# A change to a kernel

A Trainium2 kernel in raw Bass. Each change is traced through the code before it is run; then its result is given, and at the end why.

## The inputs

The reference program's inputs, by name, type and shape:

~~~text
x: float32 [6250, 128]
src: int32 [106250]
dst: int32 [106250]
edge_attr_128: float32 [106250, 128]
L0_gnn_phm_rule: float32 [4, 4, 4]
L0_gnn_W: float32 [4, 32, 32]
L0_gnn_bias: float32 [128]
L0_gnn_beta: float32 []
L1_gnn_W: float32 [128, 128]
L1_gnn_a: float32 [64]
~~~

## The kernel

This version passes the check below. Parts that the changes do not touch are left out, as marked.

~~~python
import concourse.bass as bass
from concourse import mybir
from contextlib import ExitStack
F32 = mybir.dt.float32
BF16 = mybir.dt.bfloat16
I32 = mybir.dt.int32
ALU = mybir.AluOpType
ACT = mybir.ActivationFunctionType
P = 128
def sweep(eng, count, unroll, stages, reach=2, until=None):
    def static_step(s):
        for lag, stage in stages:
            if 0 <= s - lag < count:
                stage(s - lag, (s - lag) % unroll, (s - lag) // unroll)
    turns = (count - 1) // unroll
    first = -(-(max(lag for lag, _ in stages) + reach) // unroll)
    for s in range(first * unroll):
        static_step(s)
    with eng.Fori(first, turns) as i:
        for u in range(unroll):
            for lag, stage in stages:
                stage(i * unroll + (u - lag), (u - lag) % unroll, i if u >= lag else i - 1)
    for s in range(turns * unroll, until or count + max(lag for lag, _ in stages)):
        static_step(s)
def straight(count, stages):
    for s in range(count + max(lag for lag, _ in stages)):
        for lag, stage in stages:
            if 0 <= s - lag < count:
                stage(s - lag)
def apart(eng):
    eng.nop(nofuse=True)
def later(item, n):
    return not isinstance(item, int) or item >= n
def gnn_kernel(nc, x_in, src_in, dst_in, ea_in, rule_in, w0_in, bias_in, beta_in, w1_in, a_in, out):
    N, D = x_in.shape
    E = src_in.shape[0]
    PH = rule_in.shape[0]
    DB = D // PH
    HD = a_in.shape[0] // 2
    H = D // HD
    GB = 4
    GE = GB * P
    RING = 8
    NG = -(-E // (GE * RING)) * RING
    NB = NG * GB
    CT = -(-NB // P)
    FULL = E // P
    NT = -(-N // P)
    LAST = N - (NT - 1) * P
    NBAT = -(-NT // GB)
    TW = D + 2 * H
    IN_BANK = 3
    BIG = 2.0 ** 126
    NOWHERE = -100000
    EPS = 1e-5
    WIN = GE
    HALF = RING // 2
    OFF = 512
    WXB = 4
    DVE_SLOTS = (1, 3)
    WGT = 4
    HRING = 4
    assert NT % GB == 1 and (NBAT - 1) % WXB == 0 and WGT == WXB and NG % RING == 0
    ctx = ExitStack()
    with ctx:
        def sb(name, shape, dt=F32):
            return ctx.enter_context(nc.sbuf_tensor(name, shape, dt))
        def sem(name):
            return ctx.enter_context(nc.semaphore(name))
        def sems(name, n):
            return [sem(f"{name}{i}") for i in range(n)]
        h_dram = nc.dram_tensor("h_dram", [N, D], F32, kind="Internal").ap()
        wx_dram = nc.dram_tensor("wx_dram", [N + WIN, TW], F32, kind="Internal").ap()
        flag_dram = nc.dram_tensor("flag_dram", [NB * P + P], BF16, kind="Internal").ap()
        blk_dram = nc.dram_tensor("blk_dram", [2, CT * P], I32, kind="Internal").ap()
        ident = sb("ident", [P, P])
        beta_ident = sb("beta_ident", [P, P])
        iota_i = sb("iota_i", [P, P], I32)
        iota_f = sb("iota_f", [P, P])
# ... lines 80 to 82 left out
        head_pick = sb("head_pick", [P, H])
        neg_ident = sb("neg_ident", [P, P])
        junk = sb("junk", [1, 1])
        zero_row = sb("zero_row", [1, WIN], BF16)
        beta = sb("beta", [P, 1])
        bias_all = sb("bias_all", [P, D])
# ... lines 89 to 119 left out
        FIN = 4
        pos = sb("pos", [P, 2, GE])
        elu_e = sb("elu_e", [P, 2, GE])
        fin = sb("fin", [P, 2, GE])
        def over(buffer):
            flat = buffer[:, :, :] if len(buffer.shape) == 3 else buffer[:, :, :, :].rearrange("p a b c -> p a (b c)")
            return flat.rearrange("p a b -> p (a b)")[:, 0:CT * P].rearrange("p (t e) -> p t e", e=P)
        acc = sb("acc", [P, 2, N + WIN])
        msg = sb("msg", [P, RING, GB, TW])
        meta_g = sb("meta_g", [P, RING, 2 * GB], I32)
        flags = sb("flags", [P, 2, HALF * GE + 1], BF16)
        window = sb("window", [P, RING, GB, H])
        seg_max = sb("seg_max", [P, 2, GE])
        diff = sb("diff", [P, 2, GE])
        drop = sb("drop", [P, RING])
        scale = sb("scale", [P, RING])
        carried = sb("carried", [P, 2])
        wgt = sb("wgt", [P, WGT, GB, D])
        prod = sb("prod", [P, 2, GB, D])
        onehot = sb("onehot", [P, RING, GB, P])
        onehotT = sb("onehotT", [P, 2, GE])
        log_rows = msg[:, :, :, :].rearrange("p r b t -> p (r b t)")
        res = onehot[:, 0:FIN, :, :].rearrange("p s b d -> p s (b d)")
        above = wgt[:, :, :, :].rearrange("p s b d -> p s (b d)")
        logit_v = sb("logit_v", [P, GB * H])
        logit = sb("logit", [P, WGT, GB * H])
        logit_d = sb("logit_d", [P, 2, GB * H])
        dst_i, prev_i, src_i = (over(b).bitcast(I32) for b in (pos, elu_e, fin))
        dst_f, src_f, start_f = (over(b) for b in (aggT, hT, seg_max))
        sums = ctx.enter_context(nc.psum_tensor("sums", [P, 2, 2, WIN], F32))
        row_psum = sums[:, 1, 0, :]
        wgt_psum = sums[:, 1, 1, :]
        head_wgt = sums[:, 1, 0, 0:GB * H]
        head_run = sums[0:H, 1, 1, :]
        banks = ctx.enter_context(nc.psum_tensor("banks", [P, 4, GE], F32))
        bank = [banks[:, i, :] for i in range(4)]
        own_sums, spare_sums = sums[:, 0, :, :], banks[:, 0:2, :]
        iota_psum = bank[3][:, 0:P]
        LDX = 5
        const_ready = sem("const_ready")
        self_pool = sem("self_pool")
        pads_in = sem("pads_in")
        edges_in = sem("edges_in")
        weights_in = sem("weights_in")
        x_loaded = sems("x_loaded", LDX)
        node_pad = sem("node_pad")
        setup_dve = sem("setup_dve")
        base_found = sem("base_found")
        key_rows = sem("key_rows")
        dst_rows = sem("dst_rows")
        src_rows = sem("src_rows")
        table_T = sem("table_T")
        table_out = sem("table_out")
        flags_made = sem("flags_made")
        blk_made = sem("blk_made")
        tables_stored = sem("tables_stored")
        blk_loaded = sem("blk_loaded")
        a_made = sem("a_made")
        aug_psum = sem("aug_psum")
        aug_ready = sem("aug_ready")
        phm_ready = sem("phm_ready")
        beta_ready = sem("beta_ready")
        measured = sem("measured")
        normed = sem("normed")
# ... lines 184 to 214 left out
        def layer_sems(k):
            return dict(
# ... lines 217 to 223 left out
                headed=sem(f"headed{k}"),
                added=sem(f"added{k}"),
                scanned=sem(f"scanned{k}"),
                dropped=sem(f"dropped{k}"),
                shifted=sem(f"shifted{k}"),
                unturned=sem(f"unturned{k}"),
                weighed=sem(f"weighed{k}"),
                onehots=sem(f"onehots{k}"),
                onehotsT=sem(f"onehotsT{k}"),
                spread=sem(f"spread{k}"),
# ... lines 234 to 241 left out
        L0, L1 = layer_sems(0), layer_sems(1)
        NE_DMA = 9
        W_DMA = 3 + 2 * PH + H
        self_res = sem("self_res")
        packed_ready = sem("packed_ready")
        def sweep_edges(eng, stages, until=None):
            sweep(eng, NG, RING, stages, reach=RING, until=until)
        def extent(b):
            return (1, LAST) if b == NBAT - 1 else (GB, P)
        def last(stage, back, **where):
            g = NG - 1 - back
            stage(g, g % RING, g // RING, **where)
        block = ctx.enter_context(nc.Block())
        def offsets(eng, g):
            word = eng.value_load(packed[0:1, bass.ds(g, 1)], min_val=0, max_val=(WIN - P) * (1 + OFF + OFF * OFF))
            parts = (word % OFF, word // OFF % OFF, word // (OFF * OFF))
            return [0] + [nc.s_assert_within(eng.snap(x), 0, WIN - P, skip_runtime_bounds_check_because=
                                             "9 bits each, made by a min with WIN - P") for x in parts]
        @block.sync
        def _(sp):
            def rows(flat, lo, n):
                return flat[lo:lo + n * P].rearrange("(c e) -> c e", e=P)
# ... lines 264 to 312 left out
            def store_h(b, u, use):
                sp.wait_ge(ln0_h[u], use + 1)
                if isinstance(b, int) and b == NBAT - 1:
                    sp.dma_start(h_dram[b * GE:N, :], wgt[0:LAST, u, 0, :]).then_inc(h_stored[u], 16)
                else:
                    sp.dma_start(h_dram[bass.ds(b * GE, GE), :].rearrange("(t p) d -> p t d", p=P),
                                 wgt[:, u, :, :]).then_inc(h_stored[u], 16)
            sweep(sp, NBAT, WXB, [(0, store_h)])
            def load_lists(g, s, use, k):
                half = slice(s, s + HALF)
                if later(g, RING):
                    sp.wait_ge(k["onehots"], g - (RING - HALF))
                    apart(sp)
                    if k is L0:
# ... lines 327 to 334 left out
            def load_flags(g, s, k, rows):
                if later(g, RING):
                    sp.wait_ge(k["dropped"], g - (RING - HALF))
                    apart(sp)
                run = flag_dram[bass.ds(g * GE, HALF * GE + 1)].rearrange("(a e) -> a e", a=1)
                sp.dma_start(flags[0:rows, s // HALF, :], run.to_broadcast([rows, HALF * GE + 1])
                             ).then_inc(k["flagged"][s // HALF], 16)
            def load0(g, s, use):
# ... lines 343 to 346 left out
                if isinstance(g, int) and (g + 1) * GE > E:
# ... lines 348 to 353 left out
                    if rest > 0:
                        sp.dma_start(msg[0:rest, s, whole, 0:D], ea_in[E - rest:E, :]).then_inc(L0["loaded"][s], 16)
                else:
                    sp.dma_start(msg[:, s, :, 0:D],
# ... lines 358 to 360 left out
            def flags0(g, s, use):
                if s % HALF == 0:
                    load_flags(g, s, L0, P)
            sp.wait_ge(pads_stored, 16)
            sweep_edges(sp, [(0, load0), (1, flags0)])
            sp.wait_ge(L0["onehots"], NG)
            for q in range(HRING):
                sp.wait_ge(L0["gathered"][q], 64 * (NG // HRING))
            load_lists(0, 0, 0, L1)
            def store_wx(b, u, use):
                sp.wait_ge(mid_wx, b + 1)
                if isinstance(b, int) and b == NBAT - 1:
                    sp.dma_start(wx_dram[b * GE:N, :], msg[0:LAST, u, 0, :]).then_inc(wx_stored[u], 16)
                else:
                    sp.dma_start(wx_dram[bass.ds(b * GE, GE), :].rearrange("(t p) d -> p t d", p=P),
                                 msg[:, u, :, :]).then_inc(wx_stored[u], 16)
            sweep(sp, NBAT, WXB, [(0, store_wx)])
            sp.wait_ge(packed_ready, 1)
            def load1(g, s, use):
                if s % HALF == 0 and later(g, 1):
                    load_lists(g, s, use, L1)
                if isinstance(g, int) and g == 0:
                    for u in range(WXB):
                        sp.wait_ge(wx_stored[u], 16 * ((NBAT - 1 - u) // WXB + 1))
                if later(g, RING):
                    sp.wait_ge(L1["targets"], g - (RING - 1))
                first = sp.value_load(blk_row[0:1, 1, bass.ds(g * GB, 1)], min_val=0, max_val=N - 1)
                offset = offsets(sp, g)
                for b in range(GB):
                    sp.dma_start(window[:, s, b, :], wx_dram[bass.ds(first + offset[b], P), D + H:TW]).then_inc(L1["windowed"][s], 16)
            def flags1(g, s, use):
                if s % HALF == 0:
                    load_flags(g, s, L1, H)
            sweep_edges(sp, [(0, load1), (2, flags1)])
            def store_out(b):
                t, r = extent(b)
                sp.wait_ge(fin_out, b + 1)
                if t == 1:
                    sp.dma_start(out[b * GE:N, :], res[0:r, b % FIN, 0:D]).then_inc(out_stored[b % FIN], 16)
                else:
                    sp.dma_start(out[b * GE:(b + 1) * GE, :].rearrange("(t p) d -> p t d", p=P),
                                 res[:, b % FIN, :].rearrange("p (t d) -> p t d", d=D)).then_inc(out_stored[b % FIN], 16)
# ... lines 403 to 405 left out
        def loads0(g):
            if (g + 1) * GE <= E:
                return 1
            left = max(E - g * GE, 0)
            return (left >= P) + (left % P > 0)
        @block.gpsimd
        def _(pool):
# ... lines 413 to 441 left out
            pool.memset(spare[:, :], 1.0).then_inc(self_pool, 1)
            pool.memset(zero_row[:, :], 0.0).then_inc(self_pool, 1)
            pool.memset(msg[:, :, :, :], 0.0).then_inc(self_pool, 1)
            pool.wait_ge(self_pool, 17)
            pool.memset(junk[:, :], 0.0).then_inc(const_ready, 1)
            def batch_numbers(b, u, done):
                n = 1 if isinstance(b, int) and b == NBAT - 1 else GB
                apart(pool)
                pool.tensor_copy(norm_b[:, u, :, 0:n], norm[:, :, bass.ds(b * GB, n)]).then_inc(done, 1)
            def numbers0(b, u, use):
                if later(b, WXB):
                    pool.wait_ge(ln0_h[u], use)
                batch_numbers(b, u, ln0_numbers)
            def residual(b, u, use):
                if u not in DVE_SLOTS:
                    pool.wait_ge(ln0_h[u], use + 1)
                    apart(pool)
                    last = isinstance(b, int) and b == NBAT - 1
                    t = GB if not last else 1
                    tiles = nodes[:, bass.ds(b * GB, t), :] if not last else nodes[:, b * GB:b * GB + 1, :]
                    pool.tensor_tensor(tiles, tiles, wgt[:, u, 0:t, :], ALU.add).then_inc(ln0_sum[u], 1)
            pool.wait_ge(normed, 1)
            sweep(pool, NBAT, WXB, [(0, numbers0), (2, residual)])
            for u in range(WXB):
                pool.wait_ge(h_stored[u], 16 * ((NBAT - 1 - u) // WXB + 1))
            def gather0(g, s, use):
                pool.wait_ge(L0["listed"][s // HALF], 16 * (use + 1))
                if later(g, HRING):
                    pool.wait_ge(L0["lifted"], g - (HRING - 1))
                apart(pool)
                for b in range(GB):
                    pool.indirect_dma_start(hg[:, s % HRING, b, :], None, h_dram,
                                            bass.IndirectOffsetOnAxis(ap=meta_g[:, s, b:b + 1], axis=0)
                                            ).then_inc(L0["gathered"][s % HRING], 16)
# ... lines 476 to 480 left out
            def add_bias(b):
                t = 1 if b == NBAT - 1 else GB
                tiles = nodes[:, b * GB:b * GB + t, :]
                pool.tensor_tensor(tiles, tiles, bias_all[:, :].rearrange("p (a d) -> p a d", a=1).to_broadcast([P, t, D]),
                                   ALU.add).then_inc(bias_added, 1)
            straight(NBAT, [(0, add_bias)])
            def near0(b):
                w = LAST if b == NBAT - 1 else GE
                seed = ring_h[:, b % HRING, 0:w]
                pool.wait_ge(mid_seed, b + 1)
                if b >= 2:
                    pool.wait_ge(mid_lifted, b - 1)
                pool.tensor_tensor(diff[:, b % 2, 0:w], acc[:, 1, b * GE:b * GE + w], seed, ALU.mult).then_inc(mid_near, 1)
                pool.wait_ge(mid_near, b + 1)
                pool.tensor_tensor(seed, acc[:, 0, b * GE:b * GE + w], seed, ALU.mult).then_inc(mid_quot, 1)
            straight(NBAT, [(0, near0)])
            def gather1(g, s, use):
                pool.wait_ge(L1["listed"][s // HALF], 16 * (use + 1))
                if later(g, RING):
                    pool.wait_ge(L1["multiplied"], g - (RING - 1))
                apart(pool)
                for b in range(GB):
                    pool.indirect_dma_start(msg[:, s, b, :], None, wx_dram,
                                            bass.IndirectOffsetOnAxis(ap=meta_g[:, s, b:b + 1], axis=0)
                                            ).then_inc(L1["gathered"][s], 16)
            for u in range(WXB):
                pool.wait_ge(wx_stored[u], 16 * ((NBAT - 1 - u) // WXB + 1))
            sweep_edges(pool, [(0, gather1)])
            def residual_sum(b):
                if b % 2:
                    pool.wait_ge(fin_above, b // 2 + 1)
                    tiles = above[:, b % FIN, :].rearrange("p (t d) -> p t d", d=D)
                    pool.tensor_tensor(tiles, tiles, nodes[:, b * GB:(b + 1) * GB, :], ALU.add).then_inc(fin_sum, 1)
            straight(NBAT, [(0, residual_sum)])
        @block.scalar
        def _(act):
            def h0(b, u, use):
                if u not in DVE_SLOTS:
                    act.wait_ge(ln0_numbers, b + 1)
                    if later(b, WXB):
                        act.wait_ge(h_stored[u], 16 * use)
                        act.wait_ge(ln0_sum[u], use)
                    apart(act)
                    for t in range(1 if isinstance(b, int) and b == NBAT - 1 else GB):
                        ins = act.activation(wgt[:, u, t, :], nodes[:, bass.ds(b * GB + t, 1), :].rearrange("p a d -> p (a d)"),
                                             ACT.Relu, bias=norm_b[:, u, 1, t:t + 1], scale=norm_b[:, u, 0, t:t + 1])
                    ins.then_inc(ln0_h[u], 1)
# ... lines 528 to 537 left out
            def logs(b):
                if b < RING:
                    return onehot[:, b, :, :].rearrange("p b n -> p (b n)")
                return log_rows[:, (b - RING) * GE:(b - RING + 1) * GE]
            def merge(g, s, use, k, read_out, where=own_sums):
                if not (isinstance(g, int) and g == 0):
                    node = act.value_load(blk_row[0:1, 1, bass.ds(g * GB, 1)], min_val=0, max_val=N - 1)
                act.wait_ge(k["summed"], g + 1)
                if isinstance(g, int) and g == 0:
                    if read_out is not None:
                        act.wait_ge(read_out, NBAT)
                    act.activation(acc[:, :, 0:WIN], where, ACT.Copy).then_inc(k["merged"], 1)
                    return
                act.wait_ge(k["factored"], g + 1)
                act.wait_ge(k["merged"], g)
                apart(act)
                act.activation(carried[:, :], acc[:, :, bass.ds(node, 1)].rearrange("p k a -> p (k a)"), ACT.Copy,
                               scale=scale[:, s:s + 1]).then_inc(k["acts"], 1)
                act.wait_ge(k["acts"], g)
                apart(act)
                act.activation(acc[:, 0, bass.ds(node, 1)], where[:, 0, 0:1], ACT.Identity,
                               bias=carried[:, 0:1])
                act.activation(acc[:, 1, bass.ds(node, 1)], where[:, 1, 0:1], ACT.Identity,
                               bias=carried[:, 1:2])
                act.activation(acc[:, :, bass.ds(node + 1, WIN - 1)], where[:, :, 1:WIN], ACT.Copy
                               ).then_inc(k["merged"], 1)
            act.wait_ge(weights_in, 16 * W_DMA)
            act.wait_ge(blk_loaded, 16)
            for u in range(WXB):
                if u not in DVE_SLOTS:
                    act.wait_ge(ln0_sum[u], (NBAT - 1 - u) // WXB + 1)
            def weigh0(g, s, use):
                act.wait_ge(L0["unturned"], g + 1)
                if later(g, WGT):
                    act.wait_ge(L0["summed"], g - (WGT - 1))
                act.activation(wgt[:, s % WGT, :, :], bank[2][:, :].rearrange("p (b d) -> p b d", b=GB), ACT.Exp)
                if later(g, 1):
                    act.wait_ge(L0["multiplied"], g)
                act.activation(wgt_psum, bank[2][:, :], ACT.Exp).then_inc(L0["weighed"], 1)
                act.wait_ge(L0["dropped"], g + 1)
                act.activation(scale[:, s:s + 1], drop[:, s:s + 1], ACT.Exp).then_inc(L0["factored"], 1)
            def merge0(g, s, use):
                merge(g, s, use, L0, None)
            def lift0(g, s, use):
                turn = 2 * use + (s >= HRING)
                act.wait_ge(L0["gathered"][s % HRING], 64 * (turn + 1))
                if later(g, 1):
                    act.wait_ge(L0["added"], g)
                act.activation(row_psum, ring_h[:, s % HRING, :], ACT.Copy).then_inc(L0["lifted"], 1)
            sweep_edges(act, [(5, merge0), (0, lift0), (3, weigh0)], until=NG + 4)
            act.activation(spare[:, :], spare[:, :], ACT.Ln)
            last(merge0, 0)
            act.wait_ge(L0["merged"], NG)
            def log0(b):
                w = LAST if b == NBAT - 1 else GE
                act.activation(logs(b)[:, 0:w], acc[:, 1, b * GE:b * GE + w], ACT.Ln).then_inc(mid_log, 1)
            def seed0(b):
                w = LAST if b == NBAT - 1 else GE
                act.wait_ge(mid_log, b + 1)
                if b >= HRING:
                    act.wait_ge(mid_out, b - HRING + 1)
                act.activation(ring_h[:, b % HRING, 0:w], logs(b)[:, 0:w], ACT.Exp, scale=-1.0).then_inc(mid_seed, 1)
            def lift_near0(b):
                w = LAST if b == NBAT - 1 else GE
                act.wait_ge(mid_near, b + 1)
                if b >= HRING:
                    act.wait_ge(mid_agg, b - HRING + 1)
                act.activation(bank[b % HRING][:, 0:w], diff[:, b % 2, 0:w], ACT.Copy).then_inc(mid_lifted, 1)
            for b in range(HRING):
                log0(b)
            for b in range(HRING):
                seed0(b)
            for b in range(HRING - 1):
                lift_near0(b)
            for b in range(HRING, NBAT):
                log0(b)
            lift_near0(HRING - 1)
# ... lines 615 to 620 left out
            def h1(b):
                if b >= 2:
                    act.wait_ge(mid_hT_psum, b - 1)
                for t in range(1 if b == NBAT - 1 else GB):
                    n = b * GB + t
                    ins = act.activation(hn[:, b % 2, t, :], nodes[:, n, :], ACT.Relu,
                                         bias=norm[:, 1, n:n + 1], scale=norm[:, 0, n:n + 1])
                ins.then_inc(mid_h, 1)
            straight(NBAT, [(0, h1)])
            def weigh1(g, s, use):
                act.wait_ge(L1["shifted"], g + 1)
                if later(g, 1):
                    act.wait_ge(L1["multiplied"], g)
                act.activation(head_wgt, logit_d[:, s % 2, :], ACT.Exp).then_inc(L1["headed"], 1)
                if later(g, WGT):
                    act.wait_ge(L1["summed"], g - (WGT - 1))
                act.activation(wgt[:, s % WGT, :, :].rearrange("p b (h d) -> p (b h) d", h=H),
                               logit_d[:, s % 2, :].rearrange("p (k a) -> p k a", a=1).to_broadcast([P, GB * H, HD]),
                               ACT.Exp).then_inc(L1["weighed"], 1)
                act.activation(scale[:, s:s + 1], bank[3][:, 64 + s:65 + s], ACT.Exp).then_inc(L1["factored"], 1)
            def spread1(g, s, use):
                act.wait_ge(L1["onehotsT"], g + 1)
                if later(g, 2):
                    act.wait_ge(L1["targets"], g - 1)
                act.activation(onehotT[:, s % 2, :], bank[0][:, :], ACT.Copy).then_inc(L1["spread"], 1)
            def merge1(g, s, use, where=own_sums):
                merge(g, s, use, L1, mid_agg, where)
            sweep_edges(act, [(5, weigh1), (1, spread1), (7, merge1)], until=NG + 2)
            last(weigh1, 2)
            last(merge1, 4)
            last(weigh1, 1)
            last(merge1, 3, where=spare_sums)
            last(merge1, 2)
            last(weigh1, 0)
            last(merge1, 1, where=spare_sums)
            last(merge1, 0)
            def elu(b):
                t, r = extent(b)
                y = ring_h[0:r, b % HRING, 0:t * D]
                below = bank[b % HRING][0:r, 0:t * D]
                act.wait_ge(fin_y, b + 1)
                if b % 2:
                    if b >= FIN:
                        act.wait_ge(fin_out, b - FIN + 1)
                    act.activation(above[0:r, b % FIN, 0:t * D], y, ACT.Relu).then_inc(fin_above, 1)
                act.activation(below, y, ACT.Relu, scale=-1.0).then_inc(fin_neg, 1)
                act.wait_ge(fin_neg, b + 1)
                act.activation(below, below, ACT.Exp, scale=-1.0).then_inc(fin_exp, 1)
            straight(NBAT, [(0, elu)])
        @block.vector
        def _(dve):
            dve.memset(nodes[:, NT - 1, :], 0.0).then_inc(node_pad, 1)
            links = [0]
            def link(ins):
                links[0] += 1
                ins.then_inc(setup_dve, 1)
                dve.wait_ge(setup_dve, links[0])
            def statistics(b):
                apart(dve)
                for t in range(1 if isinstance(b, int) and b == NBAT - 1 else GB):
                    ins = dve.bn_stats(stats[:, bass.ds(b * GB + t, 1), :].rearrange("p a k -> p (a k)"),
                                       nodes[:, bass.ds(b * GB + t, 1), :].rearrange("p a d -> p (a d)"))
                ins.then_inc(measured, 1)
# ... lines 684 to 715 left out
            link(dve.tensor_tensor(start_f[:, :, :], dst_i[:, :, :], prev_i[:, :, :], ALU.not_equal))
            dve.tensor_scalar(flag_b[:, :, :], start_f[:, :, :], -BIG, None, ALU.mult).then_inc(flags_made, 1)
            dve.tensor_tensor(dst_f[:, :, :], dst_f[:, :, :], blk_f[:, :, 2:3].to_broadcast([P, CT, P]), ALU.subtract
                              ).then_inc(key_rows, 1)
# ... lines 720 to 727 left out
            def h0(b, u, use):
                if u in DVE_SLOTS:
# ... lines 730 to 742 left out
                    lnx = diff[:, 0, :].rearrange("p (t d) -> p t d", d=D)
                    dve.tensor_scalar(wgt[:, u, :, :], lnx, 0.0, None, ALU.max).then_inc(ln0_h[u], 1)
                    tiles = nodes[:, bass.ds(b * GB, GB), :]
                    dve.scalar_tensor_tensor(tiles, lnx, 0.0, tiles, ALU.max, ALU.add).then_inc(ln0_part, 2)
            sweep(dve, NBAT, WXB, [(0, h0)])
            dve.wait_ge(blk_loaded, 16)
            off_b = blk_row[0:1, 0, :].rearrange("a (g b) -> a g b", b=GB)
            link(dve.tensor_scalar(packed[:, :], off_b[:, :, 3], 9, None, ALU.logical_shift_left))
            link(dve.tensor_tensor(packed[:, :], packed[:, :], off_b[:, :, 2], ALU.bitwise_or))
            link(dve.tensor_scalar(part[:, :], packed[:, :], 9, None, ALU.logical_shift_left))
            dve.tensor_tensor(packed[:, :], part[:, :], off_b[:, :, 1], ALU.bitwise_or).then_inc(packed_ready, 1)
            dve.wait_ge(weights_in, 16 * W_DMA)
# ... lines 755 to 760 left out
            dve.sem_inc(phm_ready, 1)
            dve.tensor_scalar(neg_ident[:, :], ident[:, :], -1.0, None, ALU.mult)
            dve.tensor_scalar(beta_ident[:, :], ident[:, :], beta[:, 0:1], None, ALU.mult).then_inc(beta_ready, 1)
            for j in range(2):
                ins = dve.tensor_scalar(a_heads[:, j * H:(j + 1) * H], head_mask[:, :], a_col[:, j:j + 1], None, ALU.mult)
            ins.then_inc(a_made, 1)
            dve.wait_ge(aug_psum, 1)
            dve.tensor_copy(w1_aug[:, 0:D], bank[0][:, 0:D])
            dve.tensor_copy(w1_aug[:, D:TW], bank[0][:, D:TW]).then_inc(aug_ready, 1)
            def one_hot(g, s, use, k):
                if later(g, RING):
                    dve.wait_ge(k["summed"], g - (RING - 1))
                dve.wait_ge(k["listed"][s // HALF], 16 * (use + 1))
                key = meta_g[:, s, GB:2 * GB].bitcast(F32)
                for b in range(GB):
                    ins = dve.tensor_scalar(onehot[:, s, b, :], iota_f[:, :], key[:, b:b + 1], None, ALU.is_equal)
                ins.then_inc(k["onehots"], 1)
            def segment_max(g, s, use, k, n, data):
                par = s % 2
                run = data if k is L0 else head_run
                run_end = seg_max[0:n, 1 - par, GE - 1:GE]
                lo = s % HALF * GE
                flag = flags[0:n, s // HALF, lo:lo + GE + 1]
# ... lines 784 to 792 left out
                if k is L0 and later(g, 2):
                    dve.wait_ge(L0["unturned"], g - 1)
                dve.tensor_tensor_scan(seg_max[0:n, par, ::-1], flag[:, GE:0:-1], run[:, ::-1], -BIG,
                                       ALU.add, ALU.max).then_inc(k["scanned"], 1)
                dve.wait_ge(k["scanned"], 2 * g + 2)
                if not (isinstance(g, int) and g == 0):
                    if later(g, RING):
                        dve.wait_ge(k["factored"], g - (RING - 1))
                    dve.scalar_tensor_tensor(drop[0:n, s:s + 1], run_end, seg_max[0:n, par, 0:1],
                                             flag[:, 0:1], ALU.subtract, ALU.add).then_inc(k["dropped"], 1)
                else:
                    dve.memset(drop[0:n, s:s + 1], 0.0).then_inc(k["dropped"], 1)
            def add0(g, s, use):
                base = sum(loads0(q) for q in range(s, min(g, NG) if isinstance(g, int) else 0, RING))
                want = 16 * (base + loads0(g)) if isinstance(g, int) else 16 * (use + 1)
                dve.wait_ge(L0["loaded"][s], want)
                apart(dve)
                dve.wait_ge(L0["lifted"], g + 1)
                dve.tensor_tensor(msg[:, s, :, 0:D], msg[:, s, :, 0:D],
                                  row_psum.rearrange("p (b d) -> p b d", b=GB), ALU.add
                                  ).then_inc(L0["added"], 1)
            def maxima0(g, s, use):
                dve.wait_ge(L0["msgT"], g + 1)
                segment_max(g, s, use, L0, P, bank[s % 2][:, :])
            def products0(g, s, use):
                if later(g, 2):
                    dve.wait_ge(L0["summed"], g - 1)
                dve.wait_ge(L0["weighed"], g + 1)
                dve.tensor_tensor(prod[:, s % 2, :, :], wgt_psum.rearrange("p (b d) -> p b d", b=GB), msg[:, s, :, 0:D],
                                  ALU.mult).then_inc(L0["multiplied"], 1)
            def one_hot0(g, s, use):
                if later(g, RING):
                    dve.wait_ge(L0["summed"], g - (RING - 1))
                dve.wait_ge(L0["listed"][s // HALF], 16 * (use + 1))
                key = meta_g[:, s, GB:2 * GB].bitcast(F32).rearrange("p (b a) -> p b a", a=1).to_broadcast([P, GB, P])
                steps = iota_psum.rearrange("p (a n) -> p a n", a=1).to_broadcast([P, GB, P])
                dve.tensor_tensor(onehot[:, s, :, :], steps, key, ALU.is_equal).then_inc(L0["onehots"], 1)
            dve.wait_ge(table_out, 2 * CT)
            link(dve.tensor_copy(iota_psum, iota_f[:, :]))
            sweep_edges(dve, [(0, add0), (0, one_hot0), (3, products0), (1, maxima0)])
            dve.tensor_scalar(phm_neg[:, :], phm[:, :, :].rearrange("p j b -> p (j b)"), -1.0, None, ALU.mult
                              ).then_inc(phm_turned, 1)
            def quotient0(b):
                w = LAST if b == NBAT - 1 else GE
                dve.wait_ge(mid_quot, b + 1)
                dve.wait_ge(mid_lifted, b + 1)
                rows = ring_h[:, b % HRING, 0:w]
                dve.scalar_tensor_tensor(rows, bank[b % HRING][:, 0:w], 2.0, rows, ALU.subtract, ALU.mult).then_inc(mid_agg, 1)
            def finish0(b):
                last = b == NBAT - 1
                t = 1 if last else GB
                rows = LAST if last else P
                dve.wait_ge(mid_out, b + 1)
                dve.wait_ge(bias_added, b + 1)
                tiles = nodes[0:rows, b * GB:b * GB + t, :]
                dve.tensor_tensor(tiles, tiles, sums[0:rows, b % 2, 0, 0:t * D].rearrange("p (t d) -> p t d", d=D), ALU.add
                                  ).then_inc(self_res, 1)
                dve.wait_ge(self_res, b + 1)
                statistics(b)
            straight(NBAT, [(0, quotient0), (2, finish0)])
            dve.wait_ge(measured, 2 * NBAT)
            norm_all_nodes()
            def hT1(b, u, use):
                dve.wait_ge(mid_hT_psum, b + 1)
                if later(b, 2):
                    dve.wait_ge(mid_wx_psum, b - 1)
                w = P if isinstance(b, int) and b == NBAT - 1 else GE
                dve.tensor_copy(hT[:, u % 2, 0:w], bank[u % 2][:, 0:w]).then_inc(mid_hT, 1)
            def wx1(b, u, use):
                dve.wait_ge(mid_wx_psum, b + 1)
                if later(b, WXB):
                    dve.wait_ge(wx_stored[u], 16 * use)
                if not (isinstance(b, int) and b == NBAT - 1):
                    dve.tensor_copy(msg[:, u, IN_BANK, :], sums[:, u % 2, 1, 0:TW])
                t = 1 if isinstance(b, int) and b == NBAT - 1 else IN_BANK
                dve.tensor_copy(msg[:, u, 0:t, :], bank[2 + u % 2][:, 0:t * TW].rearrange("p (t d) -> p t d", d=TW)
                                ).then_inc(mid_wx, 1)
            sweep(dve, NBAT, WXB, [(1, hT1), (3, wx1)])
            def one_hot1(g, s, use):
                one_hot(g, s, use, L1)
            def logits1(g, s, use):
                dve.wait_ge(L1["gathered"][s], 64 * (use + 1))
                dve.wait_ge(L1["targets"], g + 1)
                if later(g, 1):
                    dve.wait_ge(L1["logits"], 2 * g)
                dve.tensor_tensor(logit_v[:, :].rearrange("p (b h) -> p b h", h=H),
                                  bank[1][:, 0:GB * H].rearrange("p (b h) -> p b h", h=H),
                                  msg[:, s, :, D:D + H], ALU.add).then_inc(L1["logits"], 1)
                dve.wait_ge(L1["logits"], 2 * g + 1)
                dve.scalar_tensor_tensor(logit[:, s % WGT, :], logit_v[:, :], 0.2, logit_v[:, :], ALU.mult, ALU.max
                                         ).then_inc(L1["logits"], 1)
            def maxima1(g, s, use):
                dve.wait_ge(L1["msgT"], g + 1)
                segment_max(g, s, use, L1, H, bank[2][0:H, :])
            def shift1(g, s, use):
                dve.wait_ge(L1["unturned"], g + 1)
                if later(g, 2):
                    dve.wait_ge(L1["weighed"], g - 1)
                dve.tensor_tensor(logit_d[:, s % 2, :], logit[:, s % WGT, :], bank[3][:, 0:GB * H], ALU.subtract
                                  ).then_inc(L1["shifted"], 1)
            def products1(g, s, use):
                if later(g, 2):
                    dve.wait_ge(L1["summed"], g - 1)
                dve.wait_ge(L1["headed"], g + 1)
                head = head_wgt.rearrange("p (b h a) -> p b h a", h=H, a=1).to_broadcast([P, GB, H, HD])
                dve.tensor_tensor(prod[:, s % 2, :, :].rearrange("p b (h d) -> p b h d", h=H), head,
                                  msg[:, s, :, 0:D].rearrange("p b (h d) -> p b h d", h=H), ALU.mult
                                  ).then_inc(L1["multiplied"], 1)
            sweep_edges(dve, [(6, products1), (3, logits1), (5, shift1), (4, maxima1), (0, one_hot1)], until=NG + 2)
            last(products1, 3)
            last(shift1, 2)
# ... lines 904 to 911 left out
            def divide(b):
                t, r = extent(b)
                inv = inv_head[0:r, b % 2, 0:t * H]
                y = ring_h[0:r, b % HRING, 0:t * D]
                den = sums[0:r, b % 2, b // 2 % 2, 0:t * D].rearrange("p (k d) -> p k d", d=HD)[:, :, 0:1]
                dve.wait_ge(fin_psum, b + 1)
                dve.reciprocal(inv.rearrange("p (k a) -> p k a", a=1), den).then_inc(fin_inv, 1)
# ... lines 919 to 921 left out
                dve.wait_ge(fin_inv, b + 1)
                dve.tensor_tensor(y.rearrange("p (k d) -> p k d", d=HD),
                                  bank[b % HRING][0:r, 0:t * D].rearrange("p (k d) -> p k d", d=HD),
                                  inv.rearrange("p (k a) -> p k a", a=1).to_broadcast([r, t * H, HD]),
                                  ALU.mult).then_inc(fin_y, 1)
                if b % 2 == 0:
                    if b >= FIN:
                        dve.wait_ge(fin_out, b - FIN + 1)
                    dve.wait_ge(fin_y, b + 1)
                    dve.scalar_tensor_tensor(above[0:r, b % FIN, 0:t * D].rearrange("p (t d) -> p t d", d=D),
                                             y.rearrange("p (t d) -> p t d", d=D), 0.0,
                                             nodes[0:r, b * GB:b * GB + t, :], ALU.max, ALU.add).then_inc(fin_pos, 1)
            def finish1(b):
                t, r = extent(b)
                if b % 2:
                    dve.wait_ge(fin_sum, b // 2 + 1)
                else:
                    dve.wait_ge(fin_pos, b // 2 + 1)
                dve.wait_ge(fin_exp, b + 1)
                if b >= FIN:
                    dve.wait_ge(out_stored[b % FIN], 16 * (b // FIN))
                dve.scalar_tensor_tensor(res[0:r, b % FIN, 0:t * D], bank[b % HRING][0:r, 0:t * D], -1.0,
                                         above[0:r, b % FIN, 0:t * D], ALU.add, ALU.add).then_inc(fin_out, 1)
            straight(NBAT, [(0, divide), (2, finish1)])
        @block.tensor
        def _(pe):
            pe.wait_ge(const_ready, 1)
            pe.wait_ge(dst_rows, 1)
            pe.matmul(bank[0][:, 0:CT], group_pick[:, :], dst_f[:, :, 0], start=True, stop=True).then_inc(base_found, 1)
            pe.wait_ge(src_rows, 1)
            pe.wait_ge(key_rows, 1)
            for t in range(CT):
                if t:
                    pe.wait_ge(table_out, 2 * t - 1)
                pe.transpose(bank[2][:, 0:P], src_f[:, t, :], ident[:, :]).then_inc(table_T, 1)
                if t:
                    pe.wait_ge(table_out, 2 * t)
                pe.transpose(bank[3][:, 0:P], dst_f[:, t, :], ident[:, :]).then_inc(table_T, 1)
            pe.wait_ge(weights_in, 16 * W_DMA)
            pe.wait_ge(a_made, 1)
            pe.transpose(bank[0][:, 0:D], w1[:, :], ident[:, :])
            pe.matmul(bank[0][:, D:TW], w1[:, :], a_heads[:, :], start=True, stop=True).then_inc(aug_psum, 1)
            pe.wait_ge(aug_ready, 1)
            pe.wait_ge(packed_ready, 1)
            for par in range(1):
                for j in range(2):
                    ins = pe.matmul(sums[:, par, j, :], zero_row[0:1, 0:P], zero_row[0:1, :], start=True, stop=True)
            def segment_sums(g, s, k, where=own_sums, free=0):
                par = s % 2
                offset = offsets(pe, g)
                pe.wait_ge(k["onehots"], g + 1)
                pe.wait_ge(k["multiplied"], g + 1)
                if free:
                    pe.wait_ge(k["weighed"], g + 1)
                if later(g, 1):
                    pe.wait_ge(k["merged"], g - free)
                for b in range(GB):
                    off = offset[b]
                    for j, (what, slot) in enumerate(((prod, par), (wgt, s % WGT))):
                        ins = pe.matmul(where[:, j, bass.ds(off, P)], what[:, slot, b, :], onehot[:, s, b, :],
                                        start=(b == 0), stop=(b == GB - 1), skip_group_check=True)
                ins.then_inc(k["summed"], 1)
            def turn0(g, s, use):
                pe.wait_ge(L0["added"], g + 1)
                if later(g, 2):
                    pe.wait_ge(L0["scanned"], 2 * g - 2)
                for b in range(GB):
                    ins = pe.matmul(bank[s % 2][:, b * P:(b + 1) * P], msg[:, s, b, 0:D], beta_ident[:, :],
                                    start=True, stop=True)
                ins.then_inc(L0["msgT"], 1)
            def unturn0(g, s, use):
                if later(g, 1):
                    pe.wait_ge(L0["weighed"], g)
                pe.matmul(bank[2][:, :].rearrange("p (b d) -> p b d", b=GB), beta_ident[:, :], msg[:, s, :, 0:D],
                          start=True, stop=False, skip_group_check=True)
                pe.wait_ge(L0["scanned"], 2 * g + 2)
                for b in range(GB):
                    ins = pe.matmul(bank[2][:, b * P:(b + 1) * P], seg_max[:, s % 2, b * P:(b + 1) * P], neg_ident[:, :],
                                    start=False, stop=(b == GB - 1), skip_group_check=True)
                ins.then_inc(L0["unturned"], 1)
            def sums0(g, s, use):
                segment_sums(g, s, L0)
            pe.wait_ge(beta_ready, 1)
            sweep_edges(pe, [(4, sums0), (0, turn0), (2, unturn0)])
            pe.wait_ge(phm_ready, 1)
            pe.wait_ge(phm_turned, 1)
            def layer_out(b):
                last = b == NBAT - 1
                t, rows = (1, LAST) if last else (GB, P)
                if b >= 2:
                    pe.wait_ge(self_res, b - 1)
                pe.wait_ge(mid_agg, b + 1)
                for i in range(t):
                    ins = pe.matmul(sums[0:rows, b % 2, 0, i * D:(i + 1) * D],
                                    ring_h[:, b % HRING, i * P:i * P + rows], phm_neg[:, :], start=True, stop=True)
                ins.then_inc(mid_out, 1)
            straight(NBAT, [(0, layer_out)])
            def turn_h(b, u, use):
                pe.wait_ge(mid_h, b + 1)
                if later(b, 2):
                    pe.wait_ge(mid_hT, b - 1)
                for t in range(1 if isinstance(b, int) and b == NBAT - 1 else GB):
                    ins = pe.transpose(bank[u][:, t * P:(t + 1) * P], hn[:, u, t, :], ident[:, :])
                ins.then_inc(mid_hT_psum, 1)
            def layer_in(b, u, use):
                pe.wait_ge(mid_hT, b + 1)
                if later(b, 2):
                    pe.wait_ge(mid_wx, b - 1)
                elif isinstance(b, int) and b == 0:
                    pe.wait_ge(self_res, NBAT)
                for t in range(1 if isinstance(b, int) and b == NBAT - 1 else GB):
                    where = sums[:, u, 1, 0:TW] if t == IN_BANK else bank[2 + u][:, t * TW:(t + 1) * TW]
                    ins = pe.matmul(where, hT[:, u, t * P:(t + 1) * P], w1_aug[:, :], start=True, stop=True)
                ins.then_inc(mid_wx_psum, 1)
            sweep(pe, NBAT, 2, [(1, turn_h), (2, layer_in)])
            pe.wait_ge(mid_wx, NBAT)
            def onehotT1(g, s, use):
                pe.wait_ge(L1["onehots"], g + 1)
                if later(g, 1):
                    pe.wait_ge(L1["spread"], g)
                for b in range(GB):
                    ins = pe.transpose(bank[0][:, b * P:(b + 1) * P], onehot[:, s, b, :], ident[:, :])
                ins.then_inc(L1["onehotsT"], 1)
            def targets1(g, s, use):
                pe.wait_ge(L1["spread"], g + 1)
                pe.wait_ge(L1["windowed"][s], 16 * GB * (use + 1))
                if later(g, 1):
                    pe.wait_ge(L1["logits"], 2 * g - 1)
                for b in range(GB):
                    ins = pe.matmul(bank[1][:, b * H:(b + 1) * H], onehotT[:, s % 2, b * P:(b + 1) * P], window[:, s, b, :],
                                    start=True, stop=True)
                ins.then_inc(L1["targets"], 1)
            def turn1(g, s, use):
                pe.wait_ge(L1["logits"], 2 * g + 2)
                if later(g, 1):
                    pe.wait_ge(L1["scanned"], 2 * g - 1)
                for b in range(GB):
                    ins = pe.transpose(bank[2][0:H, b * P:(b + 1) * P], logit[:, s % WGT, b * H:(b + 1) * H], ident[:, :])
                ins.then_inc(L1["msgT"], 1)
            def unturn1(g, s, use):
                pe.wait_ge(L1["dropped"], g + 1)
                if later(g, 1):
                    pe.wait_ge(L1["shifted"], g)
                if later(g, 1):
                    pe.wait_ge(L1["factored"], g)
                pe.matmul(bank[3][:, 64 + s:65 + s], head_spread[:, :], drop[0:H, s:s + 1], start=True, stop=True)
                for b in range(GB):
                    ins = pe.transpose(bank[3][:, b * H:(b + 1) * H], seg_max[0:H, s % 2, b * P:(b + 1) * P], ident[0:H, 0:H])
                ins.then_inc(L1["unturned"], 1)
            def sums1(g, s, use, where=own_sums, free=0):
                segment_sums(g, s, L1, where, free)
            sweep_edges(pe, [(4, turn1), (1, onehotT1), (7, sums1), (2, targets1), (4, unturn1)], until=NG + 2)
            last(turn1, 1)
            last(sums1, 4)
            last(unturn1, 1)
            last(turn1, 0)
            pe.wait_ge(L1["spread"], NG)
            pe.wait_ge(L1["logits"], 2 * NG)
            last(sums1, 3, where=spare_sums, free=1)
            last(sums1, 2, free=1)
            last(unturn1, 0)
            last(sums1, 1, where=spare_sums, free=1)
            last(sums1, 0, free=1)
            def turn_out(b):
                t, r = extent(b)
                if b >= HRING:
                    pe.wait_ge(fin_out, b - HRING + 1)
                for i in range(t):
                    at = b * GE + i * P
                    pe.transpose(sums[0:r, b % 2, b // 2 % 2, i * D:(i + 1) * D], acc[:, 1, at:at + r], ident[:, :])
                    ins = pe.transpose(bank[b % HRING][0:r, i * D:(i + 1) * D], acc[:, 0, at:at + r], ident[:, :])
                ins.then_inc(fin_psum, 1)
            pe.wait_ge(L1["merged"], NG)
            straight(NBAT, [(0, turn_out)])
_INS = ["x", "src", "dst", "edge_attr_128", "L0_gnn_phm_rule", "L0_gnn_W", "L0_gnn_bias", "L0_gnn_beta",
        "L1_gnn_W", "L1_gnn_a"]
def kernel(**inputs):
# ... lines 1099 to 1103 left out
    for name in _INS:
# ... lines 1105 to 1108 left out
        args.append(nc.dram_tensor(f"in_{name}", a.shape, mybir.dt.from_np(a.dtype), kind="ExternalInput").ap())
    shape = _np.asarray(inputs["x"]).shape
    args.append(nc.dram_tensor("out_0", shape, F32, kind="ExternalOutput").ap())
# ... lines 1112 to 1115 left out
~~~

## The check

Each version is built for the chip and then run in the instruction-level simulator with its race detector on. The run must end, and the outputs must be finite and agree with the reference within bounds. A version can fail by a data race, a semaphore race, a deadlock, NaN or inf, wrong values, a read of memory that it has not written, or a refusal by the build. The simulator fills memory that was never written with NaN and refuses most reads of bytes that still belong to an earlier tile.

## Change 1, to the kernel above

~~~diff
--- before.py
+++ after.py
@@ -147,13 +147,15 @@
         dst_i, prev_i, src_i = (over(b).bitcast(I32) for b in (pos, elu_e, fin))
         dst_f, src_f, start_f = (over(b) for b in (aggT, hT, seg_max))
         sums = ctx.enter_context(nc.psum_tensor("sums", [P, 2, 2, WIN], F32))
-        row_psum = sums[:, 1, 0, :]
+        shift_psum = sums[:, 1, 0, :]
         wgt_psum = sums[:, 1, 1, :]
         head_wgt = sums[:, 1, 0, 0:GB * H]
         head_run = sums[0:H, 1, 1, :]
         banks = ctx.enter_context(nc.psum_tensor("banks", [P, 4, GE], F32))
         bank = [banks[:, i, :] for i in range(4)]
-        own_sums, spare_sums = sums[:, 0, :, :], banks[:, 0:2, :]
+        row_psum = bank[2]
+        own_sums = sums[:, 0, :, :]
+        spare_sums0, spare_sums = banks[:, 2:4, :], banks[:, 0:2, :]
         iota_psum = bank[3][:, 0:P]
         LDX = 5
         const_ready = sem("const_ready")
@@ -570,21 +572,31 @@
                 act.wait_ge(L0["unturned"], g + 1)
                 if later(g, WGT):
                     act.wait_ge(L0["summed"], g - (WGT - 1))
-                act.activation(wgt[:, s % WGT, :, :], bank[2][:, :].rearrange("p (b d) -> p b d", b=GB), ACT.Exp)
+                act.activation(wgt[:, s % WGT, :, :], shift_psum.rearrange("p (b d) -> p b d", b=GB), ACT.Exp)
                 if later(g, 1):
                     act.wait_ge(L0["multiplied"], g)
-                act.activation(wgt_psum, bank[2][:, :], ACT.Exp).then_inc(L0["weighed"], 1)
+                act.activation(wgt_psum, shift_psum, ACT.Exp).then_inc(L0["weighed"], 1)
                 act.wait_ge(L0["dropped"], g + 1)
                 act.activation(scale[:, s:s + 1], drop[:, s:s + 1], ACT.Exp).then_inc(L0["factored"], 1)
-            def merge0(g, s, use):
-                merge(g, s, use, L0, None)
+            def merge0(g, s, use, where=own_sums):
+                merge(g, s, use, L0, None, where)
             def lift0(g, s, use):
                 turn = 2 * use + (s >= HRING)
                 act.wait_ge(L0["gathered"][s % HRING], 64 * (turn + 1))
                 if later(g, 1):
                     act.wait_ge(L0["added"], g)
                 act.activation(row_psum, ring_h[:, s % HRING, :], ACT.Copy).then_inc(L0["lifted"], 1)
-            sweep_edges(act, [(5, merge0), (0, lift0), (3, weigh0)], until=NG + 4)
+            sweep_edges(act, [(5, merge0), (0, lift0), (3, weigh0)], until=NG - 1)
+            last(weigh0, 3)
+            last(merge0, 5)
+            last(weigh0, 2)
+            last(lift0, 0)
+            last(merge0, 4)
+            last(weigh0, 1)
+            last(merge0, 3, where=spare_sums0)
+            last(weigh0, 0)
+            last(merge0, 2)
+            last(merge0, 1, where=spare_sums0)
             act.activation(spare[:, :], spare[:, :], ACT.Ln)
             last(merge0, 0)
             act.wait_ge(L0["merged"], NG)
@@ -829,7 +841,15 @@
                 dve.tensor_tensor(onehot[:, s, :, :], steps, key, ALU.is_equal).then_inc(L0["onehots"], 1)
             dve.wait_ge(table_out, 2 * CT)
             link(dve.tensor_copy(iota_psum, iota_f[:, :]))
-            sweep_edges(dve, [(0, add0), (0, one_hot0), (3, products0), (1, maxima0)])
+            sweep_edges(dve, [(0, add0), (0, one_hot0), (3, products0), (1, maxima0)], until=NG - 1)
+            last(products0, 3)
+            last(maxima0, 1)
+            last(one_hot0, 0)
+            last(add0, 0)
+            last(products0, 2)
+            last(maxima0, 0)
+            last(products0, 1)
+            last(products0, 0)
             dve.tensor_scalar(phm_neg[:, :], phm[:, :, :].rearrange("p j b -> p (j b)"), -1.0, None, ALU.mult
                               ).then_inc(phm_turned, 1)
             def quotient0(b):
@@ -992,17 +1012,28 @@
             def unturn0(g, s, use):
                 if later(g, 1):
                     pe.wait_ge(L0["weighed"], g)
-                pe.matmul(bank[2][:, :].rearrange("p (b d) -> p b d", b=GB), beta_ident[:, :], msg[:, s, :, 0:D],
+                pe.matmul(shift_psum.rearrange("p (b d) -> p b d", b=GB), beta_ident[:, :], msg[:, s, :, 0:D],
                           start=True, stop=False, skip_group_check=True)
                 pe.wait_ge(L0["scanned"], 2 * g + 2)
                 for b in range(GB):
-                    ins = pe.matmul(bank[2][:, b * P:(b + 1) * P], seg_max[:, s % 2, b * P:(b + 1) * P], neg_ident[:, :],
+                    ins = pe.matmul(shift_psum[:, b * P:(b + 1) * P], seg_max[:, s % 2, b * P:(b + 1) * P], neg_ident[:, :],
                                     start=False, stop=(b == GB - 1), skip_group_check=True)
                 ins.then_inc(L0["unturned"], 1)
-            def sums0(g, s, use):
-                segment_sums(g, s, L0)
+            def sums0(g, s, use, where=own_sums, free=0):
+                segment_sums(g, s, L0, where, free)
             pe.wait_ge(beta_ready, 1)
-            sweep_edges(pe, [(4, sums0), (0, turn0), (2, unturn0)])
+            sweep_edges(pe, [(4, sums0), (0, turn0), (2, unturn0)], until=NG - 1)
+            last(unturn0, 2)
+            last(sums0, 4)
+            last(turn0, 0)
+            last(unturn0, 1)
+            pe.wait_ge(L0["onehots"], NG)
+            pe.wait_ge(L0["added"], NG)
+            last(sums0, 3, where=spare_sums0, free=1)
+            last(sums0, 2, free=1)
+            last(unturn0, 0)
+            last(sums0, 1, where=spare_sums0, free=1)
+            last(sums0, 0, free=1)
             pe.wait_ge(phm_ready, 1)
             pe.wait_ge(phm_turned, 1)
             def layer_out(b):
~~~

### Trace

1. Hunks in order.
 - Names: `shift_psum` takes `sums[:, 1, 0, :]`; `row_psum` moves to `bank[2]`; new `spare_sums0 = banks[:, 2:4, :]`, that is bank[2] and bank[3].
 - ACT: `weigh0` reads `shift_psum`; `merge0` gains `where`; the sweep stops at NG-1, with the tail written out and two merges from `spare_sums0`.
 - DVE: the sweep stops at NG-1, with a written-out tail.
 - PE: `unturn0` writes `shift_psum`; `sums0` gains `where, free`; the sweep stops at NG-1, with waits on `onehots` and `added` and a tail with two sums into `spare_sums0`.

2. Does every item still run exactly once? The sweep with `until=NG - 1` ends with step s = NG-2.
 - ACT lags 5, 0, 3 have reached merge NG-7, lift NG-2, weigh NG-5. The tail gives weigh backs 3, 2, 1, 0, merge backs 5 to 0 and lift back 0.
 - DVE has reached add and one-hot NG-2, products NG-5, maxima NG-3. The tail gives products 3, 2, 1, 0, maxima 1, 0 and one of each for the rest.
 - PE has reached sums NG-6, turn NG-2, unturn NG-4. The tail gives unturn 2, 1, 0, sums 4 to 0 and turn 0. All counts are complete and each stage stays in ascending order.

3. Can the tail lock?
 - ACT weigh(NG-4) needs `unturned` NG-3, which PE met in the sweep, and `multiplied` NG-4 from products NG-5. DVE products(NG-4) then has `weighed` NG-3. PE unturn(NG-3) needs the same `weighed` and the scan of NG-3, done in the sweep.
 - ACT merge(NG-6) uses sums of the sweep. PE sums(NG-5) waits `merged` NG-5, which that merge supplies. ACT weigh(NG-3) needs `unturned` NG-2 and `multiplied` NG-3, both available; lift(NG-1) needs `added` NG-1, done.
 - DVE maxima(NG-2) needs `msgT` NG-1 and `unturned` NG-3, done; add(NG-1) needs the lift. PE turn(NG-1) follows, then unturn(NG-2) on `weighed` NG-2.

4. The second half of the tail.
 - PE passes `onehots` NG and `added` NG. sums(NG-4, spare) needs `multiplied` NG-3 and `merged` NG-5. sums(NG-3, own) needs products(NG-3) and `merged` NG-4 from merge(NG-5), which reads the own banks before they are rewritten.
 - ACT weigh(NG-2), merge(NG-4), and DVE maxima(NG-1) after turn(NG-1) all have their counts. unturn(NG-1) needs `weighed` NG-1 and `scanned` 2·NG.
 - sums(NG-2, spare) waits `merged` NG-3, so merge(NG-4) has left the spare banks. sums(NG-1) waits `merged` NG-2, so merge(NG-3) has left the own banks. products(NG-1) needs `summed` NG-2, given by sums(NG-3). No cycle is visible.

5. Do the moved names collide?
 - `shift_psum`: PE rewrites it in `unturn0` after `pe.wait_ge(L0["weighed"], g)`. The signal is on ACT's second `Exp`, and the other reader precedes it in ACT's strict FIFO, as the Trainium skill's TensorE page states for that engine. That closes the rewrite.
 - `row_psum` in bank[2]: ACT rewrites it after `act.wait_ge(L0["added"], g)`. PE takes it only after `added` NG. Closed.
 - bank[2] was used in setup by `pe.transpose(bank[2][:, 0:P], ...)`. The copies out of it are in left-out lines, but the first lift waits for a gather whose lists come from those tables; no race follows from the printed lines.

6. bank[3] as a spare: its live part is `iota_psum = bank[3][:, 0:P]`, read by `one_hot0`. PE waits for `onehots` NG before sums(NG-4), so the overwrite of iota is ordered. Is the operand legal? `banks[:, 2:4, :]` is [P, 2, 512], the shape of `own_sums`, and each matmul writes 128 columns inside one bank.

7. Who has written all 512 columns of bank[2] and bank[3] before merge reads them? Merge reads
 `where[:, :, 1:WIN]`,
 that is columns 1 to 511 of both banks. `segment_sums` writes only
 `where[:, j, bass.ds(off, P)]`
 for four offsets, the first being 0. With offsets of, say, 0, 12, 25, 40 the written columns are 0 to 167. `start` at b = 0 clears the written bits of the bank, not data: the Trainium skill's PSUM page says that unwritten bytes of the region keep their old data. So columns 168 to 511 show what stood there earlier.

8. The source of that earlier content, bank by bank.
 - Own banks: the zero matmuls `pe.matmul(sums[:, par, j, :], zero_row[0:1, 0:P], zero_row[0:1, :], ...)` with par = 0 fill both over 512 columns. Defined.
 - bank[2]: each lift writes all 512 columns of `row_psum`. Defined and finite.
 - bank[3]: PE writes `bank[3][:, 0:P]` in the table transposes; DVE writes `iota_psum`, again columns 0 to 127. The PE block is printed whole and has no other write to bank[3] ahead of the spare sums. `lift_near0` with b = 3 fills bank[3], but on ACT after `act.wait_ge(L0["merged"], NG)`, too late. Some ACT and DVE setup lines are left out; none printed suggests a wide write there.
 - By contrast layer 1's `spare_sums` are bank[0] and bank[1], which `turn0` had filled over 512 columns.

9. Could the four windows cover bank[3] anyway? Columns 128 to 511 need offsets of exactly 128, 256 and 384, since 4 × 128 = 512 leaves no slack. That would mean that each 128-edge block moves on by exactly 128 nodes (the last by 128 or more), in both group NG-4 and group NG-2. Edges ordered by destination, with several to a node, move by much less; wholly padded blocks do not give that pattern on any printed line. So merge(NG-4), the first through `spare_sums0`, has ACT read columns of `bank[3]` that nothing wrote.

10. merge(NG-3) starts at a later node and writes 512 columns, so most of any NaN put into `acc` may be replaced before the output. The read itself has already happened.

11. Weighing. The tail counts, ring reuse and bank handovers close. The certain fault is met at `last(merge0, 3, where=spare_sums0)`: half of that operand, bank[3] beyond column 127 outside the windows, has no prior writer in the printed code. The forecast is a read of never-written memory; the nearest alternative is its report as NaN on the way. A hidden setup write to bank[3] would be the only rescue.

Verdict before the run: it reads memory that it has not written, or goes out of bounds (chance of passing: 14 in 100).

### Result

The version read memory that it had not written, or went out of bounds.

~~~text
RuntimeError: Attempt to read data for psum tensor banks (id: 2) accessed memory that's partially uninitialized
~~~

## Trying a fix

Steps 7 to 9 found it: the message's `banks` is the tensor behind `spare_sums0`, and its partly uninitialized bytes are bank[3] past column 127. A zero matmul over 512 columns must precede sums(NG-4); after the `onehots` wait, `iota_psum` is dead.

~~~diff
--- before.py
+++ after.py
@@ -1030,4 +1030,5 @@
             pe.wait_ge(L0["onehots"], NG)
             pe.wait_ge(L0["added"], NG)
+            pe.matmul(bank[3], zero_row[0:1, 0:P], zero_row[0:1, :], start=True, stop=True)
             last(sums0, 3, where=spare_sums0, free=1)
             last(sums0, 2, free=1)
~~~

The matmul defines every column of bank[3] on the same queue, ahead of both spare sums, and `summed` orders it before ACT's merge. All readers of iota have signalled `onehots` by then. Both operands are the ones already used for the own banks. bank[2] already holds finite lifted rows. No count changes. The remaining risk is a race or semaphore fault in the new tails that the uninitialized read hid, since the run stopped before their end. Chance of passing: 86 in 100.

The patched version passed the check.

The pass confirms that filling `bank[3]` before the spare sums removes the fault, and shows no second one in the tails; the patched version was not run on a chip. It is a cure: it adds no wait and takes back no part of the change. "A zero matmul over 512 columns must precede sums(NG-4)" is too strong: columns 128 to 511 would do. So would a zero matmul in setup, before DVE copies into `iota_psum`.

## Why change 1 failed

A merge may read only columns with an earlier writer. `segment_sums` does not supply one for each column, since it writes only four windows of 128 columns, and its `start` matmuls clear bits, not data. Before the change, the zero matmul over `sums[:, par, j, :]` protected `own_sums`.

A chip would read such columns too: the Trainium skill's PSUM page says that data persists from earlier kernels, so stale values could enter `acc`.

The trace in hindsight. The forecast was right. Steps 7 and 8 decided it.

Two details are false, and neither changes the verdict. Step 9 asks for offsets 128, 256 and 384 in both group NG-4 and group NG-2; group NG-4 alone would do, since its writes would leave every column of `bank[3]` written for the later read. Step 11 calls the unwritten part half of the operand; `bank[3]` is half, but at most 384 of the 1024 columns read lie beyond column 127. Recounted: offsets 0, 12, 25, 40 do reach column 167, and full cover does need 128, 256 and 384.

Step 8 rested partly on left-out setup lines, and step 9 guessed the offsets from edge order; the message and the repair settle both, since some of `banks` was unwritten at a read and a write to `bank[3]` alone removed the fault. The "hidden setup write" of step 11 is ruled out at least as a full cover.

The handover and deadlock arguments of steps 3 to 6 agree with the patched version's pass in the simulator.

To carry over. When an accumulator is moved to another PSUM bank, compare the columns its matmuls write with the columns its reader takes, and find for each new bank the earlier write that fills the difference, since a `start` matmul clears bits and not data.
